# A change to a kernel

A Trainium2 kernel in raw Bass. Each change is traced through the code before it is run; then its result is given, and at the end why.

## The inputs

From the reference program:

~~~python
kernel_name = 'mk_macaron_d1_jaxref_r4_7a5e9a'
_drawn_inputs = setup_inputs
def setup_inputs(seed: int=0):
    np.random.seed(seed)
    _w = jnp.asarray
    def _L0_attn_setup():
        import jax, jax.numpy as jnp
        import numpy as np
        DIM = 256
        NUM_HEADS = 16
        DIM_HEAD = DIM // NUM_HEADS
        def _softmax(logits, axis=-1):
            logits = logits - jnp.max(logits, axis=axis, keepdims=True)
            e = jnp.exp(logits)
            return e / jnp.sum(e, axis=axis, keepdims=True)
        key = jax.random.key(seed)
        kx, kq, kk, kv, ko = jax.random.split(key, 5)
        s = 1.0 / np.sqrt(DIM)
        return {'x': jax.random.normal(kx, (4, 512, DIM), dtype=jnp.float32), 'Wq': jax.random.uniform(kq, (DIM, DIM), jnp.float32, -s, s), 'Wk': jax.random.uniform(kk, (DIM, DIM), jnp.float32, -s, s), 'Wv': jax.random.uniform(kv, (DIM, DIM), jnp.float32, -s, s), 'Wo': jax.random.uniform(ko, (DIM, DIM), jnp.float32, -s, s)}
    _L0_attn_in = _L0_attn_setup()
    def _L0_ffn_setup():
        import jax, jax.numpy as jnp
        import numpy as np
        BLOCK = 16
        _GRID = jnp.array([0.0, 0.5, 1.0, 1.5, 2.0, 3.0, 4.0, 6.0], dtype=jnp.float32)
        _MID = jnp.array([0.25, 0.75, 1.25, 1.75, 2.5, 3.5, 5.0], dtype=jnp.float32)
        def fp4_quant_dequant(x):
            shape = x.shape
            xb = x.reshape(shape[:-1] + (shape[-1] // BLOCK, BLOCK))
            scale = jnp.max(jnp.abs(xb), axis=-1, keepdims=True) / 6.0
            scale = jnp.maximum(scale, jnp.float32(1e-12))
            xn = xb / scale
            idx = jnp.searchsorted(_MID, jnp.abs(xn))
            q = _GRID[idx] * jnp.sign(xn) * scale
            return q.reshape(shape)
        def fp4_linear(x, w):
            xq = fp4_quant_dequant(x)
            wq = fp4_quant_dequant(w)
            return jnp.einsum('bsk,nk->bsn', xq, wq)
        key = jax.random.key(seed)
        k1, k2, k3, k4 = jax.random.split(key, 4)
        H, I = (256, 704)
        x = jax.random.normal(k1, (4, 1024, H), dtype=jnp.float32)
        w_gate = jax.random.normal(k2, (I, H), dtype=jnp.float32) * 0.02
        w_up = jax.random.normal(k3, (I, H), dtype=jnp.float32) * 0.02
        w_down = jax.random.normal(k4, (H, I), dtype=jnp.float32) * 0.02
        return {'x': x, 'w_gate': w_gate, 'w_up': w_up, 'w_down': w_down}
    _L0_ffn_in = _L0_ffn_setup()
    _d = {'L0_attn_x': _L0_attn_in['x'], 'L0_attn_Wq': _L0_attn_in['Wq'], 'L0_attn_Wk': _L0_attn_in['Wk'], 'L0_attn_Wv': _L0_attn_in['Wv'], 'L0_attn_Wo': _L0_attn_in['Wo'], 'L0_ffn_w_gate': _L0_ffn_in['w_gate'], 'L0_ffn_w_up': _L0_ffn_in['w_up'], 'L0_ffn_w_down': _L0_ffn_in['w_down']}
    _x0 = _d['L0_attn_x']
    _d['L0_attn_x'] = jax.random.normal(jax.random.fold_in(jax.random.key(seed), 1), (8, 1024, 256), dtype=_x0.dtype)
    del _x0
    return _d
def setup_inputs(seed=0):
    import zlib
    import numpy as np
    out = dict(_drawn_inputs(seed))
    spreads = {}
    factors = {'L0_attn_Wq': 5.036, 'L0_attn_Wk': 4.892}
    for name, (base, spread) in spreads.items():
        noise = np.random.default_rng([zlib.crc32(name.encode()), seed]).standard_normal(out[name].shape)
        drawn = base * np.exp(spread * noise) if base else spread * noise
        out[name] = jnp.asarray(drawn.astype(out[name].dtype))
    for name, factor in factors.items():
        out[name] = (out[name] * factor).astype(out[name].dtype)
    return out
~~~

## The kernel

This version passes the check below. Parts that the changes do not touch are left out, as marked.

~~~python
import numpy as np
import concourse.bass as bass
from concourse import mybir
from contextlib import ExitStack
F32 = mybir.dt.float32
BF16 = mybir.dt.bfloat16
F32R = mybir.dt.float32r
U32 = mybir.dt.uint32
ALU = mybir.AluOpType
ACT = mybir.ActivationFunctionType
AX = mybir.AxisListType
P = 128
BATCH, SEQ, DIM = 8, 1024, 256
HIDDEN = 704
HEADS, DH = 16, 16
ROWS = BATCH * SEQ
TILES = ROWS // P
SEQ_TILES = SEQ // P
KD = DIM // P
KH = -(-HIDDEN // P)
LAST_H = HIDDEN - (KH - 1) * P
# ... lines 22 to 24 left out
CHUNK = 512
# ... lines 26 to 32 left out
GROUP = 4
GROUPS = HEADS // GROUP
STACK = 6 * DH
STACK_MAX = STACK + 2
VCOLS = DH + 1
VPAD = 32
RING = 4
# ... lines 40 to 48 left out
def build(nc, x_in, wq_in, wk_in, wv_in, wo_in, wg_in, wu_in, wd_in, y_out):
    V, S, G, T = nc.vector, nc.scalar, nc.gpsimd, nc.tensor
    top = ExitStack()
    with top:
        def sem(name):
            return top.enter_context(nc.semaphore(name))
        def sb(ctx, name, shape, dt):
            return ctx.enter_context(nc.sbuf_tensor(name, shape, dt))
        bank = [top.enter_context(nc.psum_tensor(f"bank{i}", [P, CHUNK], F32)) for i in range(4)]
# ... lines 58 to 60 left out
            return [sb(ctx, f"{name}_{part}", shape, F32R) for part in ("hi", "lo")]
        wguT = split_weight(top, "wguT", [P, KD, 2 * HIDDEN])
        wdT = split_weight(top, "wdT", [P, KH, DIM])
        woT = split_weight(top, "woT", [P, KD, DIM])
        ident = sb(top, "ident", [P, P], F32)
        neg_ident = sb(top, "neg_ident", [P, P], F32R)
        ident_bf = sb(top, "ident_bf", [P, P], BF16)
        mask_qk = sb(top, "mask_qk", [P, GROUP, P], BF16)
        mask_kq = sb(top, "mask_kq", [P, P], BF16)
# ... lines 70 to 75 stand in the diff
        v_ones = nc.dram_tensor("v_ones", [TILES, P, HEADS, VCOLS], F32, kind="Internal").ap()
        max_rows = nc.dram_tensor("max_rows", [BATCH * GROUPS, 2, GROUP * SEQ], BF16, kind="Internal").ap()
        attn_rows = nc.dram_tensor("attn_rows", [ROWS, DIM], F32, kind="Internal").ap()
        x_view = x_in.rearrange("b (t p) d -> p (b t) d", p=P)
        y_view = y_out.rearrange("b (t p) d -> p (b t) d", p=P)
        x_loaded = [sem(f"x_loaded{i}") for i in range(BATCH)]
        with ExitStack() as ctx:
            raw = [sb(ctx, "raw_gate", [P, KH, DIM], F32), sb(ctx, "raw_up", [P, KH, DIM], F32),
                   sb(ctx, "raw_down", [P, KD, HIDDEN], F32)]
            raw_qkvo = sb(ctx, "raw_qkvo", [P, 4, KD, DIM], F32)
            WN = KH * DIM
# ... lines 87 to 89 left out
            mm = sb(ctx, "w_magic", [P, WN], F32)
            uu = sb(ctx, "w_u", [P, WN], F32)
            zeroed, consts, negated, w_step, w_rec, w_over, w_fp4, w_ready, w_tp, w_hi, w_rest, w_lo = (
                sem(n) for n in ("w_zeroed", "consts", "negated", "w_step", "w_rec", "w_over", "w_fp4", "w_ready",
                                 "w_tp", "w_hi", "w_rest", "w_lo"))
            w_loaded = [sem(f"w_loaded{i}") for i in range(4)]
# ... lines 96 to 110 left out
            for o in range(KD):
                for n in range(KH):
                    cols = P if n < KH - 1 else LAST_H
# ... lines 114 to 120 left out
                def _(sp):
                    sp.wait_ge(zeroed, 1)
                    for w, src in enumerate((wg_in, wu_in)):
                        full = (KH - 1) * P
                        sp.dma_start(raw[w][:, 0:KH - 1, :],
                                     src[0:full, :].rearrange("(n p) k -> p n k", p=P)).then_inc(w_loaded[w], 16)
                        sp.dma_start(raw[w][0:LAST_H, KH - 1, :], src[full:HIDDEN, :]).then_inc(w_loaded[w], 16)
                    sp.dma_start(raw[2][:, :, :], wd_in.rearrange("(o p) n -> p o n", p=P)).then_inc(w_loaded[2], 16)
                    for w, src in enumerate((wq_in, wk_in, wv_in, wo_in)):
                        sp.dma_start(raw_qkvo[:, w, :, :],
                                     src.rearrange("(o p) k -> p o k", p=P)).then_inc(w_loaded[3], 16)
                    for b in range(BATCH):
                        t = slice(b * SEQ_TILES, (b + 1) * SEQ_TILES)
                        sp.dma_start(xs[:, t, :], x_view[:, t, :]).then_inc(x_loaded[b], 16)
# ... lines 135 to 236 left out
                def _(act):
                    def copy(q, part, ready, copied):
                        act.wait_ge(ready, q + 1)
                        for slot, (_, _, dst, cols, rows) in enumerate(fours[q]):
                            last = S.copy(dst[part], place(q, slot, cols, rows))
                        last.then_inc(copied, 1)
                    for q in range(len(fours)):
                        copy(q, 0, w_tp, w_hi)
                        if q:
                            copy(q - 1, 1, w_rest, w_lo)
                    copy(len(fours) - 1, 1, w_rest, w_lo)
# ... lines 248 to 251 left out
        def feed_forward(phase, store):
# ... lines 253 to 255 left out
            with ExitStack() as ctx:
# ... lines 257 to 298 left out
                with nc.Block() as block:
# ... lines 300 to 458 left out
                    def _(pe):
# ... lines 460 to 467 left out
                        def step(i, par):
# ... lines 469 to 491 left out
                            if ok(i - 2):
                                done(pe, "hT_hi", i - 2)
                                for at, rows, src, dst in HT_PIECES:
                                    last = T.matmul(hT_ps[at][0:rows, src], neg_ident[0:rows, 0:rows],
                                                    hT[0][0:rows, par, dst], start=False, stop=True,
                                                    skip_group_check=True)
# ... lines 498 to 507 left out
                                last.then_inc(s["down"], 1)
                        steps(pe, step)
                    if store:
                        @block.sync
                        def _(sp):
                            with sp.Fori(0, TILES // 2) as it:
                                sp.wait_ge(s["resid"], it * 2 + (base + 2))
# ... lines 515 to 520 stand in the diff
        v_out = [sem(f"qkv_v_out{i}") for i in range(2)]
        def project_qkv():
            s = qkv_sem
            CT = CHUNK // P
            CHUNKS = ROWS // CHUNK
            with ExitStack() as ctx:
                stats = sb(ctx, "qkv_stats", [P, CT, 6], F32)
# ... lines 528 to 531 left out
                zT = [sb(ctx, f"qkv_zT_{part}", [P, 2, KD, CHUNK], F32R) for part in ("hi", "lo")]
# ... lines 533 to 538 left out
                def done(eng, name, c):
                    if isinstance(c, int) and c < 0:
                        return
                    eng.wait_ge(s[name], c + 1)
                def part_done(eng, name, c, j, per):
                    if isinstance(c, int) and c < 0:
                        return
# ... lines 546 to 557 stand in the diff
                    return flat(xs[:, bass.ds(c * CT + t, 1), :])
                with nc.Block() as block:
                    @block.vector
                    def _(dve):
                        def step(c, par, turn):
                            def rests(js):
                                for j in js:
# ... lines 565 to 582 left out
                            if has(c + 1):
                                done(dve, "zT_hi", c + 1)
                                for k in range(KD):
                                    last = V.tensor_tensor(zT[1][:, 1 - par, k, :], zT_ps[:, k, :],
# ... lines 587 to 654 left out
                    def _(act):
                        act.wait_ge(s["ones"], 1)
                        def step(c, par, turn):
                            def highs(js):
                                for j in js:
                                    part_done(act, "qk", c, j, 4)
                                    S.copy(parts[:, par, j, 0, :], qk_ps[j][:, :]).then_inc(s["hi"], 1)
                            if has(c):
                                if not (isinstance(c, int) and c < 2):
                                    act.wait_ge(parts_out[par], turn * 64)
                                    act.wait_ge(v_out[par], turn * 16)
# ... lines 666 to 671 left out
                            if has(c):
                                for j in range(2):
                                    part_done(act, "rest", c, j, 4)
                                    S.copy(parts[:, par, j, 1, :], rest[:, par, j, :]).then_inc(s["mid"], 1)
                                highs((2, 3))
                                for j in range(2, 4):
                                    part_done(act, "rest", c, j, 4)
                                    S.copy(parts[:, par, j, 1, :], rest[:, par, j, :]).then_inc(s["mid"], 1)
# ... lines 680 to 686 left out
                    def _(sp):
                        def step(c, par, turn):
                            if not has(c):
                                return
                            done(sp, "lo", c * 4 + 3)
                            for j in range(4):
                                m = (j % 2) * P
                                sp.dma_start(qk_parts[j // 2][:, m:m + P, bass.ds(c * CHUNK, CHUNK)]
                                             .rearrange("a p c -> p a c"), parts[:, par, j, :, :]
                                             ).then_inc(parts_out[par], 16)
                            done(sp, "v_sb", c * 2 + 1)
# ... lines 698 to 713 stand in the diff
            STEPS = [(0, t) for t in range(4)] + [(1, t) for t in range(8)]
            NS = len(STEPS)
            widths = [CHUNK - max(0, t - 4 * j) * P for j, t in STEPS]
            UNITS = []
# ... lines 718 to 733 stand in the diff
                mT = sb(ctx, "mT", [GROUP * SEQ_TILES, 2, P], BF16)
                o_sb = sb(ctx, "o_sb", [P, CHUNK], F32)
# ... lines 736 to 742 stand in the diff
                    if isinstance(value, int) and value <= 0:
                        return
                    eng.wait_ge(s[name], value)
                def groups(eng, group):
                    for g in range(GROUPS):
                        group(0, g, False)
                    with eng.Fori(1, BATCH - 1) as b:
# ... lines 750 to 753 left out
                LAST = (BATCH - 1, GROUPS - 1)
                def later(b, g, ahead, last):
                    if last and g + ahead >= GROUPS:
                        return None
                    return b + (g + ahead) // GROUPS, (g + ahead) % GROUPS
                def before(b, g):
                    if g:
                        return b, g - 1
                    return None if isinstance(b, int) and b == 0 else (b - 1, GROUPS - 1)
# ... lines 763 to 783 stand in the diff
                            once(sp, "m_lo", n, 1)
                            once(sp, "m_hi", n, 1)
                            slot = max_rows[bass.ds(n, 1), :, :].rearrange("o a c -> (o a) c")
# ... lines 787 to 793 stand in the diff
                            once(sp, "ao", n2, 1)
# ... lines 795 to 815 stand in the diff
                            sp.wait_ge(ao_stored[j], 16 * NG)
                    def loaded(eng, b, g):
# ... lines 818 to 854 stand in the diff
                                              skip_group_check=True)
# ... lines 856 to 862 stand in the diff
                            for name in ("probsA", "probsB"):
                                once(pe, name, n * NS, i + 1)
# ... lines 865 to 932 stand in the diff
                            for i, w in enumerate(widths):
                                for pair, (sc, pr) in enumerate(pairs):
                                    once(act, sc, n * NS, i + 1)
                                    once(act, "pv", n * NS, i - 1)
                                    S.activation(probs[:, pair, i % 2, :, 0:w], scores[pair][:, :, 0:w], ACT.Exp,
                                                 scale=DH ** -0.5).then_inc(s[pr], 1)
                                if i == 0 and prev:
# ... lines 940 to 1011 stand in the diff
        a_loaded = [sem(f"a_loaded{i}") for i in range(A_RING)]
        def project_out():
            s = out_sem
            CT = CHUNK // P
            CHUNKS = ROWS // CHUNK
            with ExitStack() as ctx:
                a = sb(ctx, "out_a", [P, A_RING, CT, DIM], F32)
                aT = [sb(ctx, f"out_aT_{part}", [P, 2, KD, CHUNK], F32R) for part in ("hi", "lo")]
                aT_ps = wide
                proj_ps = (bank[0:2], bank[2:4])
                def done(eng, name, c):
                    if isinstance(c, int) and c < 0:
                        return
                    eng.wait_ge(s[name], c + 1)
                def has(c):
                    return not isinstance(c, int) or 0 <= c < CHUNKS
                def chunks(eng, step):
                    for c in range(-1, A_RING):
                        step(c, c % A_RING, c // A_RING)
                    with eng.Fori(1, CHUNKS // A_RING - 1) as turn:
                        for n in range(A_RING):
                            step(turn * A_RING + n, n, turn)
                    for c in range(CHUNKS - A_RING, CHUNKS):
                        step(c, c % A_RING, c // A_RING)
                with nc.Block() as block:
                    @block.sync
                    def _(sp):
                        def step(c, r, turn):
                            if has(c):
                                done(sp, "aT", c - A_RING)
                                sp.dma_start(a[:, r, :, :], attn_rows[bass.ds(c * CHUNK, CHUNK), :]
                                             .rearrange("(t p) c -> p t c", p=P)).then_inc(a_loaded[r], 16)
                        chunks(sp, step)
                    @block.tensor
                    def _(pe):
                        def step(c, r, turn):
# ... lines 1048 to 1068 left out
                    def _(act):
                        def step(c, r, turn):
                            if has(c + 1):
                                buf = (r + 1) % 2
                                done(act, "proj", c - 1)
                                done(act, "aT", c + 1)
                                for k in range(KD):
                                    last = S.copy(aT[0][:, buf, k, :], aT_ps[buf][:, k, :])
                                last.then_inc(s["aT_hi"], 1)
                        chunks(act, step)
                    @block.vector
                    def _(dve):
                        def step(c, r, turn):
                            if has(c + 1):
                                buf = (r + 1) % 2
                                done(dve, "aT_hi", c + 1)
                                for k in range(KD):
                                    last = V.tensor_tensor(aT[1][:, buf, k, :], aT_ps[buf][:, k, :],
# ... lines 1087 to 1119 left out
~~~

## The check

Each version is built for the chip and then run in the instruction-level simulator with its race detector on. The run must end, and the outputs must be finite and agree with the reference within bounds. A version can fail by a data race, a semaphore race, a deadlock, NaN or inf, wrong values, a read of memory that it has not written, or a refusal by the build. The simulator fills memory that was never written with NaN and refuses most reads of bytes that still belong to an earlier tile.

## Change 1, to the kernel above

~~~diff
--- before.py
+++ after.py
@@ -70,6 +70,10 @@
         relu_bias = sb(top, "relu_bias", [P, 1], F32)
         minus_half = sb(top, "minus_half", [P, 4], F32)
         eps_tile = sb(top, "eps_tile", [P, 4], F32)
+        def group_buffers(ctx, r):
+            return (sb(ctx, f"q_stack{r}", [P, GROUP, SEQ], BF16), sb(ctx, f"k_stack{r}", [P, GROUP, SEQ], BF16),
+                    sb(ctx, f"v_group{r}", [P, SEQ_TILES, GROUP, VCOLS], F32))
+        ring = [group_buffers(top, 0)]
         until_qkv = top.enter_context(ExitStack())
         wqkvT = split_weight(until_qkv, "wqkvT", [P, 3, KD, DIM])
         qk_parts = [nc.dram_tensor(f"{n}_parts", [3, DIM, ROWS], BF16, kind="Internal").ap() for n in "qk"]
@@ -515,6 +519,28 @@
                                 sp.dma_start(y_view[:, bass.ds(it * 2, 2), :],
                                              xs[:, bass.ds(it * 2, 2), :]).then_inc(s["stored"], 16)
                             sp.wait_ge(s["stored"], 16 * (TILES // 2))
+        att_sem = {n: sem(f"att_{n}") for n in
+                   ("cleared smax reduced mx mT m_hi m_lo m_stored scoresA scoresB probsA probsB pv o_sb oT "
+                    "rl ao filled").split()}
+        stack_loaded = [sem(f"stack_loaded{r}") for r in range(RING)]
+        max_loaded = [sem(f"max_loaded{r}") for r in range(RING)]
+        ao_stored = [sem(f"ao_stored{r}") for r in range(2)]
+        LOADS = 6 + 6 + 1
+        def fill(sp, b, g):
+            r = g % RING
+            qs, ks, vs = ring[r]
+            cols = bass.ds(b * SEQ, SEQ)
+            q, k = (p[:, g * GROUP * DH:(g + 1) * GROUP * DH, cols].rearrange("a (h d) t -> a d h t", d=DH)
+                    for p in qk_parts)
+            at = 0
+            for part, times in ((0, 3), (1, 2), (2, 1)):
+                for n in range(times):
+                    sp.dma_start(qs[at:at + DH, :, :], q[part]).then_inc(stack_loaded[r], 16)
+                    sp.dma_start(ks[at:at + DH, :, :], k[n]).then_inc(stack_loaded[r], 16)
+                    at += DH
+            sp.dma_start(vs[:, :, :, :].rearrange("p t h d -> p t (h d)"),
+                         v_ones[bass.ds(b * SEQ_TILES, SEQ_TILES), :, g * GROUP:(g + 1) * GROUP, :]
+                         .rearrange("t p h d -> p t (h d)")).then_inc(stack_loaded[r], 16)
         qkv_sem = {n: sem(f"qkv_{n}") for n in
                    "stats aggr eps rstd z zT zT_hi zT_lo qk hi rest mid lo v v_sb ones".split()}
         parts_out = [sem(f"qkv_parts_out{i}") for i in range(2)]
@@ -546,12 +572,14 @@
                     eng.wait_ge(s[name], c * per + (j + 1))
                 def has(c):
                     return not isinstance(c, int) or 0 <= c < CHUNKS
-                def chunks(eng, step):
+                def chunks(eng, step, before_last=None):
                     for c in range(-2, 2):
                         step(c, c % 2, c // 2)
                     with eng.Fori(0, (CHUNKS - 4) // 2) as it:
                         for par in range(2):
                             step(it * 2 + (2 + par), par, it + 1)
+                    if before_last:
+                        before_last()
                     for c in range(CHUNKS - 2, CHUNKS):
                         step(c, c % 2, c // 2)
                 def tile(c, t):
@@ -698,16 +726,16 @@
                             sp.dma_start(v_ones[bass.ds(c * CT, CT), :, :, :].rearrange("t p h d -> p t (h d)"),
                                          vst[:, par, :, :, :].rearrange("p t h d -> p t (h d)")
                                          ).then_inc(v_out[par], 16)
-                        chunks(sp, step)
+                        def fill_first():
+                            assert SEQ // CHUNK <= CHUNKS - 4
+                            for par in range(2):
+                                sp.wait_ge(v_out[par], 16 * (CHUNKS // 2 - 2))
+                                sp.wait_ge(parts_out[par], 64 * (CHUNKS // 2 - 2))
+                            fill(sp, 0, 0)
+                        chunks(sp, step, fill_first)
                         for par in range(2):
                             sp.wait_ge(v_out[par], 16 * (CHUNKS // 2))
                             sp.wait_ge(parts_out[par], 64 * (CHUNKS // 2))
-        att_sem = {n: sem(f"att_{n}") for n in
-                   ("cleared smax reduced mx mT m_hi m_lo m_stored scoresA scoresB probsA probsB pv o_sb oT "
-                    "rl ao filled").split()}
-        stack_loaded = [sem(f"stack_loaded{r}") for r in range(RING)]
-        max_loaded = [sem(f"max_loaded{r}") for r in range(RING)]
-        ao_stored = [sem(f"ao_stored{r}") for r in range(2)]
         def attention():
             s = att_sem
             NG = BATCH * GROUPS
@@ -718,16 +746,44 @@
             for t in range(SEQ_TILES):
                 for c in range(1 + t // 4):
                     w = min(CHUNK, (t + 1) * P - c * CHUNK)
-                    per = CHUNK // w
+                    per = CHUNK // w if t else 2
                     UNITS += [(h, per, t, c, w) for h in range(0, GROUP, per)]
             NU = len(UNITS)
-            BEFORE = [round(NU * sum(widths[:i]) / sum(widths)) for i in range(NS + 1)]
-            SLOTS = {1: (0, 1, 0, 0, 0), 2: (1, 0, 0, 1, 0), 3: (1, 0, 1, 0, 1), 4: (1, 1, 0, 1, 1), 5: (1, 1, 1, 1, 1)}
-            LOADS = 6 + 6 + 1
+            MAX_STEP = 7
+            turned = list(range(MAX_STEP, NS)) + list(range(MAX_STEP))
+            units_of, seen = {}, 0
+            for i in turned:
+                first = round(NU * seen / sum(widths))
+                seen += widths[i]
+                units_of[i] = [(2 if i >= MAX_STEP else 1, u) for u in range(first, round(NU * seen / sum(widths)))]
+            EARLY = sum(len(units_of[i]) for i in range(MAX_STEP, NS))
+            SLOTS = {0: (0, 0, 0, 0, 0), 1: (0, 1, 0, 0, 0), 2: (1, 0, 0, 1, 0), 3: (1, 0, 1, 0, 1), 4: (1, 1, 0, 1, 1),
+                     5: (1, 1, 1, 1, 1)}
+            TURN_OUT = {1: 1, 5: 0}
+            BANKS = 3
+            ENTRIES, plan = [], {}
+            def enter(what):
+                ENTRIES.append(what)
+                return len(ENTRIES) - 1
+            for i in range(NS):
+                plan[i], left = [], list(units_of[i])
+                for part, count in enumerate(SLOTS[len(left)]):
+                    plan[i].append(("part", part))
+                    for n in range(count):
+                        plan[i].append(("entry", enter(("unit", *left.pop(0)))))
+                    if i == MAX_STEP and part == 2:
+                        plan[i].append(("entry", enter(("turn_max",))))
+                if i in TURN_OUT:
+                    plan[i].append(("entry", enter(("turn_out", TURN_OUT[i]))))
+            NE = len(ENTRIES)
+            assert NE == NU + 3 and NE % BANKS == 0
+            bank_of = {what: e % BANKS for e, what in enumerate(ENTRIES)}
+            FIRST = ([("unit", 0, u) for u in range(NU)] + [("unit", 1, u) for u in range(2)] + [("turn_max", 0)]
+                     + [("unit", 1, u) for u in range(2, EARLY)])
+            first_bank_of = {what: e % BANKS for e, what in enumerate(FIRST)}
             with ExitStack() as ctx:
-                qs = sb(ctx, "q_stack", [P, RING, GROUP, SEQ], BF16)
-                ks = sb(ctx, "k_stack", [P, RING, GROUP, SEQ], BF16)
-                vs = sb(ctx, "v_group", [P, RING, SEQ_TILES, GROUP, VCOLS], F32)
+                for r in range(1, RING):
+                    ring.append(group_buffers(ctx, r))
                 probs = sb(ctx, "probs", [P, 2, 2, 2, CHUNK], F32)
                 part_max = sb(ctx, "part_max", [P, GROUP, SEQ_TILES, 2], F32)
                 row_max = sb(ctx, "row_max", [P, GROUP * SEQ_TILES], F32)
@@ -736,7 +792,8 @@
                 rl = sb(ctx, "rl", [P, 4, GROUP], F32)
                 ao = sb(ctx, "ao", [P, 2, 4, GROUP * DH], F32)
                 scores = wide
-                o_ps, misc_ps, smax_ps = bank[0], bank[1], bank[2:4]
+                o_ps, turn_ps = bank[0], bank[1:1 + BANKS]
+                max_bank = turn_ps[bank_of["turn_max",]]
                 pairs = (("scoresA", "probsA"), ("scoresB", "probsB"))
                 def once(eng, name, n, k):
                     value = n + k
@@ -763,21 +820,6 @@
                 with nc.Block() as block:
                     @block.sync
                     def _(sp):
-                        def fill(b, g):
-                            r = g % RING
-                            cols = bass.ds(b * SEQ, SEQ)
-                            q, k = (p[:, g * GROUP * DH:(g + 1) * GROUP * DH, cols]
-                                    .rearrange("a (h d) t -> a d h t", d=DH) for p in qk_parts)
-                            at = 0
-                            for part, times in ((0, 3), (1, 2), (2, 1)):
-                                for n in range(times):
-                                    sp.dma_start(qs[at:at + DH, r, :, :], q[part]).then_inc(stack_loaded[r], 16)
-                                    sp.dma_start(ks[at:at + DH, r, :, :], k[n]).then_inc(stack_loaded[r], 16)
-                                    at += DH
-                            sp.dma_start(vs[:, r, :, :, :].rearrange("p t h d -> p t (h d)"),
-                                         v_ones[bass.ds(b * SEQ_TILES, SEQ_TILES), :,
-                                                g * GROUP:(g + 1) * GROUP, :].rearrange("t p h d -> p t (h d)")
-                                         ).then_inc(stack_loaded[r], 16)
                         def send_max(b, g):
                             r = g % RING
                             n = b * GROUPS + g
@@ -787,7 +829,7 @@
                             sp.dma_start(slot.rearrange("a (u q) -> u a q", q=P), mT[:, :, :]
                                          ).then_inc(s["m_stored"], 16)
                             sp.wait_ge(s["m_stored"], n * 16 + 16)
-                            sp.dma_start(qs[STACK:STACK_MAX, r, :, :].rearrange("p h t -> p (h t)"), slot
+                            sp.dma_start(ring[r][0][STACK:STACK_MAX, :, :].rearrange("p h t -> p (h t)"), slot
                                          ).then_inc(max_loaded[r], 16)
                         def send_out(b, g, j):
                             n2 = (b * GROUPS + g) * 2 + j
@@ -795,21 +837,21 @@
                             rows = attn_rows[bass.ds(b * SEQ + j * CHUNK, CHUNK), g * GROUP * DH:(g + 1) * GROUP * DH]
                             sp.dma_start(rows.rearrange("(t p) c -> p t c", p=P), ao[:, j, :, :]
                                          ).then_inc(ao_stored[j], 16)
-                        for g in range(3):
-                            fill(0, g)
+                        for g in range(1, 3):
+                            fill(sp, 0, g)
                         send_max(0, 0)
                         def group(b, g, last):
                             n = b * GROUPS + g
                             prev, nxt = before(b, g), later(b, g, 3, last)
                             if nxt:
                                 once(sp, "pv", n * NS, 0)
-                                fill(*nxt)
+                                fill(sp, *nxt)
                             if prev:
                                 send_out(*prev, 1)
+                            send_out(b, g, 0)
                             nxt = later(b, g, 1, last)
                             if nxt:
                                 send_max(*nxt)
-                            send_out(b, g, 0)
                         groups(sp, group)
                         send_out(*LAST, 1)
                         for j in range(2):
@@ -818,37 +860,53 @@
                         eng.wait_ge(stack_loaded[g % RING], b * (16 * LOADS) + 16 * LOADS)
                     @block.tensor
                     def _(pe):
-                        pe.wait_ge(s["filled"], 1)
-                        def max_units(b, g, lo, hi):
-                            r = g % RING
-                            n = b * GROUPS + g
-                            for u in range(lo, hi):
-                                h0, per, t, c, w = UNITS[u]
-                                ps = smax_ps[u % 2][:, 0:per * w].rearrange("p (h w) -> p h w", h=per)
-                                once(pe, "reduced", n * NU, u - 1)
-                                for e in range(per):
-                                    mm = T.matmul(ps[:, e, :], qs[0:STACK, r, h0 + e, t * P:(t + 1) * P],
-                                                  ks[0:STACK, r, h0 + e, c * CHUNK:c * CHUNK + w],
-                                                  start=e == 0, stop=True, skip_group_check=True)
-                                if c == t // 4:
-                                    mm = T.matmul(ps[:, :, w - P:w], ident_bf[:], mask_qk[:, 0:per, :], start=False,
-                                                  stop=True, skip_group_check=True)
-                                mm.then_inc(s["smax"], 1)
-                        def turn_max(b, g):
-                            n = b * GROUPS + g
-                            once(pe, "mx", n, 1)
-                            if not (isinstance(n, int) and n <= 1):
-                                once(pe, "ao", n * 2, -2)
-                            T.transpose(misc_ps[0:GROUP * SEQ_TILES, 0:P], row_max[:], ident[:]).then_inc(s["mT"], 1)
+                        def bank_free(b, g, e):
+                            e -= BANKS
+                            while True:
+                                if e < 0:
+                                    prev = before(b, g)
+                                    if prev is None:
+                                        once(pe, "reduced", 0, NU + EARLY)
+                                        once(pe, "m_lo", 0, 1)
+                                        return
+                                    (b, g), e = prev, e + NE
+                                last = isinstance(b, int) and b == BATCH - 1
+                                kind, *which = ENTRIES[e]
+                                n = b * GROUPS + g
+                                if kind == "unit" and later(b, g, which[0], last):
+                                    once(pe, "reduced", (n + which[0]) * NU, which[1] + 1)
+                                    return
+                                if kind == "turn_max" and later(b, g, 1, last):
+                                    once(pe, "m_lo", n + 1, 1)
+                                    return
+                                if kind == "turn_out" and (which[0] == 0 or before(b, g)):
+                                    once(pe, "ao", n * 2, 1 if which[0] == 0 else 0)
+                                    return
+                                e -= BANKS
+                        def max_unit(b, g, u, ps):
+                            qs, ks, _ = ring[g % RING]
+                            h0, per, t, c, w = UNITS[u]
+                            out = ps[:, 0:per * w].rearrange("p (h w) -> p h w", h=per)
+                            for e in range(per):
+                                mm = T.matmul(out[:, e, :], qs[0:STACK, h0 + e, t * P:(t + 1) * P],
+                                              ks[0:STACK, h0 + e, c * CHUNK:c * CHUNK + w],
+                                              start=e == 0, stop=True, skip_group_check=True)
+                            if c == t // 4:
+                                mm = T.matmul(out[:, :, w - P:w], ident_bf[:], mask_qk[:, 0:per, :], start=False,
+                                              stop=True, skip_group_check=True)
+                            mm.then_inc(s["smax"], 1)
+                        def turn_max(b, g, ps):
+                            once(pe, "mx", b * GROUPS + g, 1)
+                            T.transpose(ps[0:GROUP * SEQ_TILES, 0:P], row_max[:], ident[:]).then_inc(s["mT"], 1)
                         def score_head(b, g, i, pair, e):
-                            r = g % RING
+                            qs, ks, _ = ring[g % RING]
                             n = b * GROUPS + g
                             j, t = STEPS[i]
                             h = 2 * pair + e
                             if e == 0:
                                 once(pe, pairs[pair][1], n * NS, i)
-                            mm = T.matmul(scores[pair][:, e, 0:widths[i]], ks[0:STACK_MAX, r, h, t * P:(t + 1) * P],
-                                          qs[0:STACK_MAX, r, h, (j + 1) * CHUNK - widths[i]:(j + 1) * CHUNK],
+                            mm = T.matmul(scores[pair][:, e, 0:widths[i]], ks[0:STACK_MAX, h, t * P:(t + 1) * P],
+                                          qs[0:STACK_MAX, h, (j + 1) * CHUNK - widths[i]:(j + 1) * CHUNK],
                                           start=True, stop=True)
                             if t >= 4 * j:
                                 mm = T.matmul(scores[pair][:, e, 0:P], ident_bf[:], mask_kq[:], start=False, stop=True,
@@ -856,7 +914,7 @@
                             if e == 1:
                                 mm.then_inc(s[pairs[pair][0]], 1)
                         def values(b, g, i):
-                            r = g % RING
+                            vs = ring[g % RING][2]
                             n = b * GROUPS + g
                             j, t = STEPS[i]
                             w = widths[i]
@@ -865,68 +923,74 @@
                             if t == 0:
                                 once(pe, "o_sb", n * 2, j)
                             for h in range(GROUP):
-                                mm = T.matmul(o_ps[h * VPAD:h * VPAD + VCOLS, CHUNK - w:CHUNK], vs[:, r, t, h, :],
+                                mm = T.matmul(o_ps[h * VPAD:h * VPAD + VCOLS, CHUNK - w:CHUNK], vs[:, t, h, :],
                                               probs[:, h // 2, i % 2, h % 2, 0:w],
                                               start=t == 0, stop=t == 4 * j + 3)
                             mm.then_inc(s["pv"], 1)
-                        def turn_out(b, g, j):
-                            n = b * GROUPS + g
-                            once(pe, "o_sb", n * 2, j + 1)
-                            if isinstance(n, int):
-                                once(pe, "m_lo", 0, min(n + 2, NG))
-                            else:
-                                once(pe, "m_lo", n, 2)
-                            once(pe, "ao", n * 2, j)
+                        def turn_out(b, g, j, ps):
+                            once(pe, "o_sb", (b * GROUPS + g) * 2, j + 1)
                             for t in range(4):
-                                mm = T.transpose(misc_ps[:, t * P:(t + 1) * P], o_sb[:, t * P:(t + 1) * P], ident[:])
+                                mm = T.transpose(ps[:, t * P:(t + 1) * P], o_sb[:, t * P:(t + 1) * P], ident[:])
                             mm.then_inc(s["oT"], 1)
                         loaded(pe, 0, 0)
-                        max_units(0, 0, 0, NU)
-                        turn_max(0, 0)
-                        loaded(pe, 0, 1)
-                        max_units(0, 1, 0, NU)
+                        for e, (kind, g, *which) in enumerate(FIRST):
+                            if e >= BANKS:
+                                kind_before, g_before, *which_before = FIRST[e - BANKS]
+                                if kind_before == "unit":
+                                    once(pe, "reduced", g_before * NU, which_before[0] + 1)
+                                else:
+                                    once(pe, "m_lo", g_before, 1)
+                            if kind == "unit":
+                                if g and which[0] == 0:
+                                    loaded(pe, 0, g)
+                                max_unit(0, g, *which, turn_ps[e % BANKS])
+                            else:
+                                turn_max(0, g, turn_ps[e % BANKS])
+                        pe.wait_ge(s["filled"], RING)
                         def group(b, g, last):
-                            prev, nxt, ahead = before(b, g), later(b, g, 1, last), later(b, g, 2, last)
+                            prev = before(b, g)
                             pe.wait_ge(max_loaded[g % RING], b * 16 + 16)
-                            if ahead:
-                                loaded(pe, *ahead)
                             for i in range(NS):
-                                slots = SLOTS[BEFORE[i + 1] - BEFORE[i]]
-                                u = BEFORE[i]
-                                for part in range(5):
-                                    if part < 4:
-                                        score_head(b, g, i, part // 2, part % 2)
-                                    elif i:
+                                if i == MAX_STEP and later(b, g, 2, last):
+                                    loaded(pe, *later(b, g, 2, last))
+                                for what, at in plan[i]:
+                                    if what == "part" and at < 4:
+                                        score_head(b, g, i, at // 2, at % 2)
+                                    elif what == "part" and i:
                                         values(b, g, i - 1)
-                                    elif prev:
+                                    elif what == "part" and prev:
                                         values(*prev, NS - 1)
-                                    if ahead:
-                                        max_units(*ahead, u, u + slots[part])
-                                        u += slots[part]
-                                if i == 1 and prev:
-                                    turn_out(*prev, 1)
-                                if i == 3 and nxt:
-                                    turn_max(*nxt)
-                                if i == 6:
-                                    turn_out(b, g, 0)
+                                    elif what == "entry":
+                                        kind, *which = ENTRIES[at]
+                                        ps = turn_ps[at % BANKS]
+                                        if kind == "unit" and later(b, g, which[0], last):
+                                            bank_free(b, g, at)
+                                            max_unit(*later(b, g, which[0], last), which[1], ps)
+                                        elif kind == "turn_max" and later(b, g, 1, last):
+                                            bank_free(b, g, at)
+                                            turn_max(*later(b, g, 1, last), ps)
+                                        elif kind == "turn_out" and (which[0] == 0 or prev):
+                                            bank_free(b, g, at)
+                                            turn_out(*((b, g) if which[0] == 0 else prev), which[0], ps)
                         groups(pe, group)
                         values(*LAST, NS - 1)
-                        turn_out(*LAST, 1)
+                        once(pe, "ao", 0, 2 * NG - 1)
+                        turn_out(*LAST, 1, turn_ps[bank_of["turn_out", 1]])
                     @block.scalar
                     def _(act):
                         act.wait_ge(s["cleared"], 2)
-                        def m_hi(b, g):
+                        def m_hi(b, g, ps):
                             n = b * GROUPS + g
                             once(act, "mT", n, 1)
                             if not (isinstance(n, int) and n == 0):
                                 act.wait_ge(s["m_stored"], n * 16)
-                            S.copy(mT[:, 0, :], misc_ps[0:GROUP * SEQ_TILES, 0:P]).then_inc(s["m_hi"], 1)
+                            S.copy(mT[:, 0, :], ps[0:GROUP * SEQ_TILES, 0:P]).then_inc(s["m_hi"], 1)
                         def copy_out(b, g, j):
                             n = b * GROUPS + g
                             once(act, "pv", n * NS, (4, 12)[j])
                             once(act, "oT", n * 2, j)
                             S.copy(o_sb[:], o_ps[:, :]).then_inc(s["o_sb"], 1)
-                        m_hi(0, 0)
+                        m_hi(0, 0, turn_ps[first_bank_of["turn_max", 0]])
                         def group(b, g, last):
                             n = b * GROUPS + g
                             prev, nxt = before(b, g), later(b, g, 1, last)
@@ -940,72 +1004,83 @@
                                     copy_out(*prev, 1)
                                 if i == 4:
                                     copy_out(b, g, 0)
-                                    if nxt:
-                                        m_hi(*nxt)
+                                if i == MAX_STEP and nxt:
+                                    m_hi(*nxt, max_bank)
                         groups(act, group)
                         copy_out(*LAST, 1)
+                    @block.gpsimd
+                    def _(pool):
+                        for r in range(RING):
+                            G.memset(ring[r][1][STACK:STACK_MAX, :, :], -1.0).then_inc(s["filled"], 1)
                     @block.vector
                     def _(dve):
-                        for r in range(RING):
-                            mm = V.memset(ks[STACK:STACK_MAX, r, :, :], -1.0)
                         V.memset(part_max[:], MASKED).then_inc(s["cleared"], 1)
                         V.memset(o_ps[:, :], 0.0).then_inc(s["cleared"], 1)
                         dve.wait_ge(s["cleared"], 2)
-                        V.memset(rl[:], 0.0).then_inc(s["filled"], 1)
-                        def reduce_units(b, g, lo, hi):
+                        def reduce_unit(b, g, u, ps):
                             n = b * GROUPS + g
-                            for u in range(lo, hi):
-                                h0, per, t, c, w = UNITS[u]
-                                if u == 0:
-                                    once(dve, "mx", n, 0)
-                                once(dve, "smax", n * NU, u + 1)
-                                V.tensor_reduce(part_max[:, h0:h0 + per, t, c],
-                                                smax_ps[u % 2][:, 0:per * w].rearrange("p (h w) -> p h w", h=per),
-                                                AX.X, ALU.max).then_inc(s["reduced"], 1)
+                            h0, per, t, c, w = UNITS[u]
+                            if u == 0:
+                                once(dve, "mx", n, 0)
+                            once(dve, "smax", n * NU, u + 1)
+                            V.tensor_reduce(part_max[:, h0:h0 + per, t, c],
+                                            ps[:, 0:per * w].rearrange("p (h w) -> p h w", h=per),
+                                            AX.X, ALU.max).then_inc(s["reduced"], 1)
                         def finish_max(b, g):
                             n = b * GROUPS + g
                             once(dve, "reduced", n * NU, NU)
                             once(dve, "mT", n, 0)
                             V.tensor_reduce(row_max[:], part_max[:, :, :, :].rearrange("p h t c -> p (h t) c"),
                                             AX.X, ALU.max).then_inc(s["mx"], 1)
-                        def m_lo(b, g):
+                        def m_lo(b, g, ps):
                             n = b * GROUPS + g
                             once(dve, "m_hi", n, 1)
-                            V.tensor_tensor(mT[:, 1, :], misc_ps[0:GROUP * SEQ_TILES, 0:P], mT[:, 0, :],
+                            V.tensor_tensor(mT[:, 1, :], ps[0:GROUP * SEQ_TILES, 0:P], mT[:, 0, :],
                                             ALU.subtract).then_inc(s["m_lo"], 1)
+                        def sums(j):
+                            return turn_ps[bank_of["turn_out", j]][:, :].rearrange("p (t h c) -> p t h c", t=4, h=GROUP)
+                        def one_over(b, g, j):
+                            n = b * GROUPS + g
+                            once(dve, "ao", n * 2, j)
+                            once(dve, "oT", n * 2, j + 1)
+                            V.reciprocal(rl[:, :, :], sums(j)[:, :, :, DH:DH + 1].rearrange("p t h o -> p t (h o)")
+                                         ).then_inc(s["rl"], 1)
                         def divide(b, g, j):
                             n = b * GROUPS + g
-                            once(dve, "oT", n * 2, j + 1)
-                            sums = misc_ps[:, :].rearrange("p (t h c) -> p t h c", t=4, h=GROUP)
-                            V.reciprocal(rl[:, :, :], sums[:, :, :, DH:DH + 1].rearrange("p t h o -> p t (h o)")
-                                         ).then_inc(s["rl"], 1)
                             once(dve, "rl", n * 2, j + 1)
                             if not (isinstance(n, int) and n == 0):
                                 dve.wait_ge(ao_stored[j], n * 16)
                             V.tensor_tensor(ao[:, j, :, :].rearrange("p t (h d) -> p t h d", h=GROUP),
-                                            sums[:, :, :, 0:DH],
+                                            sums(j)[:, :, :, 0:DH],
                                             rl[:, :, :].unsqueeze(3).broadcast_to([P, 4, GROUP, DH]),
                                             ALU.mult).then_inc(s["ao"], 1)
-                        reduce_units(0, 0, 0, NU)
-                        finish_max(0, 0)
-                        reduce_units(0, 1, 0, 4)
-                        m_lo(0, 0)
-                        reduce_units(0, 1, 4, NU)
-                        finish_max(0, 1)
+                        for e, (kind, g, *which) in enumerate(FIRST):
+                            if kind == "unit":
+                                reduce_unit(0, g, *which, turn_ps[e % BANKS])
+                            if (kind, g, *which) == ("unit", 0, NU - 1):
+                                finish_max(0, 0)
+                            if (kind, g, *which) == ("unit", 1, 3):
+                                m_lo(0, 0, turn_ps[first_bank_of["turn_max", 0]])
                         def group(b, g, last):
-                            prev, nxt, ahead = before(b, g), later(b, g, 1, last), later(b, g, 2, last)
+                            prev, nxt = before(b, g), later(b, g, 1, last)
                             for i in range(NS):
-                                if ahead:
-                                    reduce_units(*ahead, BEFORE[i], BEFORE[i + 1])
-                                if i == 2 and prev:
-                                    divide(*prev, 1)
-                                if i == 5 and nxt:
-                                    m_lo(*nxt)
-                                if i == 7:
-                                    divide(b, g, 0)
-                            if ahead:
-                                finish_max(*ahead)
+                                units = [(later(b, g, ahead, last), u, turn_ps[bank_of["unit", ahead, u]])
+                                         for ahead, u in units_of[i] if later(b, g, ahead, last)]
+                                halves = {2: (prev, 1), 6: ((b, g), 0)}.get(i)
+                                if i == MAX_STEP and nxt:
+                                    finish_max(*nxt)
+                                if halves and halves[0]:
+                                    one_over(*halves[0], halves[1])
+                                for of, u, ps in units[:1]:
+                                    reduce_unit(*of, u, ps)
+                                if halves and halves[0]:
+                                    divide(*halves[0], halves[1])
+                                if i == MAX_STEP + 1 and nxt:
+                                    m_lo(*nxt, max_bank)
+                                for of, u, ps in units[1:]:
+                                    reduce_unit(*of, u, ps)
                         groups(dve, group)
+                        one_over(*LAST, 1)
                         divide(*LAST, 1)
         out_sem = {n: sem(f"out_{n}") for n in "aT aT_hi aT_lo proj resid".split()}
         A_RING = 4
~~~

### Trace

1. The hunks, in order.
   - `group_buffers` and `ring[0]` move into `top`.
   - `att_sem` and `fill` move before the QKV phase.
   - `chunks` gains `before_last`.
   - The QKV sync queue runs `fill(sp, 0, 0)` before the last two chunks.
   - `UNITS` uses `per` = 2 at t = 0. `ENTRIES`, `plan` and `FIRST` distribute units, one max turn and two output turns over `turn_ps = bank[1:4]`.
   - The sync queue swaps `send_out(b, g, 0)` and `send_max`.
   - PE gets `bank_free`, and `filled` is now awaited at 4.
   - ACT's `m_hi` moves to step 7.
   - The memsets of the k-stack's last rows move to gpsimd.
   - DVE gets `reduce_unit`, `one_over` and `divide`, with a new order inside a step.

2. `ring[0]` takes 8192 + 8192 + 2176 = 18560 bytes and is now live in every phase. Its total in the FFN and QKV phases cannot be formed, because allocations there are left out. In attention the four slots cost 74240 bytes, as before.

3. Does the early fill read DRAM before it lands? Columns 0..1023 are chunks 0 and 1. With CHUNKS = 16 the waits are `v_out` >= 96 and `parts_out` >= 384, six chunks per parity. Seven per parity have been issued (c = 0..13). The Trainium skill's DMA page warns that DMAs in flight on one semaphore can fill each other's count. Here ACT runs `act.wait_ge(parts_out[par], turn * 64)` with turn = 6 before chunks 12 and 13 are written into `parts`, so six are complete before the seventh is issued. `v_out` is guarded likewise by `turn * 16`. Chunks 14 and 15 write columns from 7168 on, which are disjoint. The line quoted closes this.

4. The memsets write partitions 96..97 of `ring[r][1]`, and `fill` writes 0..95. `max_unit` reads `0:STACK`. `score_head` reads the rows after `pe.wait_ge(s["filled"], RING)`, which four gpsimd increments meet. The `rl` memset is gone, but `reciprocal` writes all of `rl` first. The `o_ps` memset now reaches PE through `reduced`, since DVE waits `cleared` >= 2 before any reduction. This closes.

5. Unit count by t = 0..7: 2, 2, 4, 4, 5, 6, 8, 8, so NU = 39, NE = 42 and the assert holds. The widths are 512, 384, 256, 128, then 512 five times, 384, 256, 128, with sum 4608.
   - Running from step 7 the rounded cuts are 4, 9, 12, 14, 15, then 20, 23, 25, 26, 30, 35, 39.
   - Step 7 has units 0..3, step 8 has 4..8, step 9 has 9..11, step 10 has 12 and 13, step 11 has 14. EARLY = 15.
   - Steps 0..6 have 15..19, 20..22, 23..24, 25, 26..29, 30..34, 35..38.

6. Entry numbers.
   - Step 0: e0..4. Step 1: e5..7, then `turn_out` 1 at e8. Step 2: e9, e10. Step 3: e11. Step 4: e12..15.
   - Step 5: e16..20, then `turn_out` 0 at e21. Step 6: e22..25.
   - Step 7 has four units and slots (1, 1, 0, 1, 1): u0 = e26, u1 = e27, `turn_max` = e28 (after part 2), u2 = e29, u3 = e30.
   - Step 8 has five units, one after each part: u4 = e31 up to u8 = e35.

7. The prologue `FIRST`: group 0's units are e0..38, group 1's u0 and u1 are e39 and e40, `turn_max` is e41, and u2..14 are e42..54. At e44 (u4) PE waits for e41, that is `m_lo` >= 1. DVE runs `m_lo` right after `("unit", 1, 3)`, which is e43, and e43 needs only e40. ACT's `m_hi` needs `mT` from e41. No cycle here: `m_lo` precedes u4's reduction.

8. Output turns in a group. In step 2 DVE does `one_over`, u23 (e9), `divide`, u24. PE's first need for e8's bank is e11, in step 3. In step 6 DVE does `one_over`, u35 (e22), `divide`, then the rest, and the first need for e21's bank is e24. The single unit reduced ahead of `divide` is already issued both times. These close.

9. Is the same true of the max turn? Take group (0, 0), n = 0. PE in step 7 issues e26, e27, then `turn_max(0, 1)` at e28 after `mx` >= 2. DVE meets that with `finish_max(*nxt)` at the top of step 7. Then e29 and e30 wait for u0 and u1, which DVE reduces in step 7. DVE finishes u0..u3 and enters step 8.

10. PE's next entry is e31, unit 4 of group (0, 2), in bank 31 % 3 = 1. `bank_free` subtracts BANKS and finds e28, `kind == "turn_max"`, with `later(b, g, 1, last)` = (0, 1). It executes `once(pe, "m_lo", n + 1, 1)`, a wait for `m_lo` >= 2. Only one `m_lo` increment exists so far, from the prologue.

11. DVE's step 8 has `halves` None, then `for of, u, ps in units[:1]: reduce_unit(*of, u, ps)`. The first unit is u4, so it waits `smax` >= 2 * 39 + 5 = 83. PE has given 82 (78 for groups 0 and 1, then u0..u3). Only after that does the code reach `if i == MAX_STEP + 1 and nxt: m_lo(*nxt, max_bank)`, the sole source of the second increment.

12. Can another engine break this? ACT's `m_hi` at step 7 needs `mT` >= 2, which e28 gives, and `m_stored` >= 16, which the sync queue gives from `send_max(0, 0)`. That raises `m_hi`, not `m_lo`. The 83rd `smax` comes only from PE's `max_unit` behind its wait. PE waits for `m_lo` 2 and DVE for `smax` 83, each behind the other in program order. The Trainium skill's PSUM page gives DVE a strict FIFO and keeps PE's MATMULs in program order, so neither queue can pass its wait.

13. Remaining places. `row_max` is rewritten after `mT` >= n, and `part_max` after `mx`. Slot reuse waits `pv` >= n * 12. `send_out(b, g, 0)` before `send_max` needs `ao` 2n + 1 from step 6, earlier than `m_lo`, so the swap is harmless. No race was found ahead of step 8.

14. Weighing: the certain fault is the circular wait in the first group's step 8, between e31's wait on `m_lo` and DVE's reduction of u4 placed before `m_lo`. It does not depend on timing. A lack of space in the phases with left-out allocations is only possible. The forecast is a deadlock in attention.

Verdict before the run: it deadlocks (chance of passing: 4 in 100).

### Result

The version deadlocked.

~~~text
DeadlockException: Deadlock detected!
simulate(): machine quiescent with 45 timeline(s) still parked — deadlock:
  core 0 I-10893: parked on SemWait { wait: SyncWait { sync_type: semaphore, id: 96, ant_name: Some("barrier_Pool_Activation_PE_DVE_SP_gather"), wait_mode: sem_ge_imm, wait_value: Some(4), wait_reg: None }, receive_overhead_ns: 8 }
  core 0 I-3610: parked on SemWait { wait: SyncWait { sync_type: semaphore, id: 169, ant_name: Some("att_m_lo"), wait_mode: sem_ge_imm, wait_value: Some(2), wait_reg: None }, receive_overhead_ns: 0 }
  core 0 I-4395: parked on SemWait { wait: SyncWait { sync_type: semaphore, id: 169, ant_name: Some("att_m_lo"), wait_mode: sem_ge_imm, wait_value: Some(2), wait_reg: None }, receive_overhead_ns: 29 }
~~~

## Trying a fix

Steps 9 to 12 already found this fault. The message's two waits on att_m_lo for 2 fit the count at e31 in step 10; DVE, held on smax 83, never reaches m_lo. The list is cut: 45 timelines are parked and three are printed. A repair must run m_lo before u4's reduction.

~~~diff
--- before.py
+++ after.py
@@ -1072,10 +1072,10 @@
                                 if halves and halves[0]:
                                     one_over(*halves[0], halves[1])
+                                if i == MAX_STEP + 1 and nxt:
+                                    m_lo(*nxt, max_bank)
                                 for of, u, ps in units[:1]:
                                     reduce_unit(*of, u, ps)
                                 if halves and halves[0]:
                                     divide(*halves[0], halves[1])
-                                if i == MAX_STEP + 1 and nxt:
-                                    m_lo(*nxt, max_bank)
                                 for of, u, ps in units[1:]:
                                     reduce_unit(*of, u, ps)
~~~

After u3, m_lo needs only m_hi. ACT gets mT from e28 and both step 7 scores before e31, so m_hi arrives, m_lo reaches 2 and e31 proceeds. The output turns keep their order: e11 and e24 wait for a divide with only e9 or e22 reduced before it. No count or space changes. The remaining risk is a race or wrong value later in attention that the deadlock hid; recounting the bank and buffer waits shows none. Chance of passing: 90 in 100.

The patched version passed the check.

The run confirms that the patch cures the fault: attention ends and every checked output agrees; a chip run was not made. It gives up no overlap: e31 needs the bank that `m_lo` frees, so u4 could not be reduced before `m_lo` in any case. The try's "A repair must run m_lo before u4's reduction" is false: entering `turn_max` at `part == 3` makes it e29, whose bank returns at e32, unit 5, which DVE reduces after the old place of `m_lo`. This is read from the code and was not run.

## Why change 1 failed

The deciding rule comes from the code: a wait's only remaining increment stood, in another engine's program order, behind a wait that depended on it. The skill pages give strict FIFO on DVE and matmuls in program order, so a chip would hang too (not run). Before the change the reduction could come first without harm, because the units used `smax_ps` and the max turn used `misc_ps`.

The trace in hindsight. Steps 9 to 12 decided it, resting on the entry numbers of steps 5 and 6, and these hold when recounted. Step 2 left the space total open because of left-out allocations. The run shows that the build accepted it, and the patched version passed. That pass also agrees with steps 3, 4 and 8 on the early fill, the memsets and the output turns, though no run tested those hunks alone.

To carry over. When work that had its own PSUM bank is merged into a shared rotating ring, list for each entry the wait that frees its bank, and check that no wait ahead of the freeing instruction in its engine's program order depends on the entry that reuses the bank.
